# A change to a kernel

A Trainium2 kernel in Tile. Each change is traced through the code before it is run; then its result is given, and at the end why.

## The inputs

From the reference program:

~~~python
kernel_name = 'mk_decoder_preln_d1_seqx_r4_c10cc1'
~~~

The reference program's inputs, by name, type and shape:

~~~text
x: float32 [2, 512, 1024]
pos_BxS: int32 [2, 512]
ctx_1024: float32 [2, 1024, 256]
L0_attn_q_weight: float32 [1024, 1024]
L0_attn_q_scale: float32 [1024]
L0_attn_k_weight: float32 [256, 1024]
L0_attn_k_scale: float32 [256]
L0_attn_v_weight: float32 [256, 1024]
L0_attn_v_scale: float32 [256]
L0_attn_o_weight: float32 [1024, 1024]
L0_attn_o_scale: float32 [1024]
L0_xattn_attn_read_w: float32 [256, 3, 4]
L0_xattn_attn_read_g: float32 [768]
L0_xattn_attn_read_b: float32 [768]
L0_xattn_qkv_w: float32 [3, 256, 256]
L0_xattn_attn_wod_w: float32 [264, 256]
L0_xattn_attn_wab_w: float32 [112, 256]
L0_xattn_attn_wab_b: float32 [112]
L0_xattn_attn_du_w: float32 [256, 8]
L0_xattn_attn_du_b: float32 [256]
L0_xattn_mlp_read_w: float32 [256, 2, 4]
L0_xattn_mlp_read_g: float32 [512]
L0_xattn_mlp_read_b: float32 [512]
L0_xattn_mlp_wod_w: float32 [264, 1024]
L0_xattn_mlp_wab_w: float32 [112, 1024]
L0_xattn_mlp_wab_b: float32 [112]
L0_xattn_mlp_du_w: float32 [256, 8]
L0_xattn_mlp_du_b: float32 [256]
L0_ffn_gate: float32 [8, 16]
L0_ffn_kernel: float32 [1024, 1024]
L0_ffn_bias: float32 [1024]
L0_ffn_lora_A: float32 [16, 32, 1024]
L0_ffn_lora_B: float32 [16, 1024, 32]
L0_ffn_lora_A_shared: float32 [32, 1024]
L0_ffn_lora_B_shared: float32 [1024, 32]
~~~

## The kernel

This version passes the check below. Parts that the changes do not touch are left out, as marked.

~~~python
import math
from contextlib import ExitStack
import numpy as np
import concourse.bass as bass
import concourse.tile as tile
from concourse import mybir
from concourse.masks import make_identity
from concourse._compat import with_exitstack
F32 = mybir.dt.float32
BF16 = mybir.dt.bfloat16
I32 = mybir.dt.int32
AF = mybir.ActivationFunctionType
ALU = mybir.AluOpType
AX = mybir.AxisListType
P = 128
NB = 2
S = 512
NT = S // P
D = 1024
ND = D // P
H = 256
NOUT = H + 112 + 8
EPS = 1e-5
TWO_PI = 2.0 * math.pi
def _head_bits(v, bits):
    m, e = math.frexp(v)
# ... lines 27 to 51 stand in the diff
        e = ctx.enter_context
        self.cp = e(tc.tile_pool(name="const", bufs=1))
        self.sb = e(tc.tile_pool(name="sb", bufs=1))
        self.ps = e(tc.tile_pool(name="ps", bufs=1, space=bass.MemoryType.PSUM))
        dram = e(tc.tile_pool(name="dram", bufs=1, space=bass.MemoryType.DRAM))
        self.kept = [[dram.tile([P, D], F32, name=f"kept{b}{q}") for q in range(NT)] for b in range(NB)]
        self.turn = 0
        self.n = 0
    def _name(self, what):
# ... lines 61 to 71 stand in the diff
        return self.sb.tile(shape, F32, tag=tag, name=self._name(tag), bufs=bufs)
    def const(self, shape, what, dtype=F32, tag=None):
        return self.cp.tile(shape, dtype, tag=tag or what, name=what)
    def bank(self, shape, dtype=F32):
# ... lines 76 to 97 stand in the diff
        self.tc.keep_in_program_order(self.nc.sync.dma_start(out=dst, in_=src))
    def exp_and_log(self):
        self.tc.keep_in_program_order(
            self.nc.scalar.preload_act_table_set("natural_log_exp_and_others")
        )
    def constants(self):
        nc = self.nc
        self.ident = self.const([P, P], "ident")
        make_identity(nc, self.ident)
        self.ident16 = self.const([P, P], "ident16", BF16)
        nc.vector.tensor_copy(self.ident16, self.ident)
        self.ones = self.const([P, P], "ones")
        nc.gpsimd.memset(self.ones, 1.0)
        self.ones16 = self.const([P, P], "ones16", BF16)
# ... lines 112 to 121 left out
        self.parts = [self.const([P, NT, 4, 32], f"parts{i}", BF16) for i in range(2)]
# ... lines 123 to 128 left out
        nc.vector.tensor_reduce(
            self.eye, self.ident.rearrange("p (j r) -> p r j", j=4), AX.X, ALU.add
        )
    def nan_to_num(self, dst, y):
        nc = self.nc
        m = self.row(list(y.shape), I32)
        nc.gpsimd.tensor_scalar(m, y, 0.0, 0.0, ALU.mult, ALU.is_equal)
        nc.gpsimd.tensor_scalar(dst, y, 1e6, -1e6, ALU.min, ALU.max)
        nc.vector.scalar_tensor_tensor(dst, y, 0.0, dst, ALU.max, ALU.min)
        nc.vector.copy_predicated(dst, m, y)
    def statistics(self, parts, n=1):
        nc = self.nc
        mv = self.small([P, n, 2], f"mv{n}")
        for o in range(n):
# ... lines 143 to 163 stand in the diff
            self.evacuate(dst[:, 4 * g : 4 * g + 4, :], self.transposes(src, g))
    def addends(self, d, src):
        nc = self.nc
        rest = self.row(list(src.shape))
        nc.scalar.copy(d[0], src)
        nc.vector.tensor_tensor(rest, src, d[0], ALU.subtract)
        nc.scalar.copy(d[1], rest)
        nc.gpsimd.tensor_tensor(d[2], rest, d[1], ALU.subtract)
# ... lines 172 to 178 stand in the diff
    def maxima(self, q, k, causal, done, before):
        nc = self.nc
        mx = self.small([P, NT, 4], "mx")
        for qt in range(NT):
            nk = (qt + 1) * P if causal else S
            s = self.scores(
                lambda j: q(j, qt * P, (qt + 1) * P), lambda j: k(j, 0, nk), slice(0, nk), not causal
            )
# ... lines 187 to 193 stand in the diff
            yield nk / 512 * 1.1 + 0.1
            t = next(before, None)
            if t is not None:
                yield t
        parts = self.parts[self.flip]
        self.flip = 1 - self.flip
        rest = self.small([P, NT, 4], "rest")
        nc.vector.tensor_scalar(parts[:, :, :, 0], mx, -1.0, None, ALU.mult)
        nc.vector.scalar_tensor_tensor(rest, mx, -1.0, parts[:, :, :, 0], ALU.mult, ALU.subtract)
        nc.vector.tensor_copy(parts[:, :, :, 1], rest)
        nc.vector.tensor_tensor(parts[:, :, :, 2], rest, parts[:, :, :, 1], ALU.subtract)
# ... lines 205 to 211 stand in the diff
            yield 0.4
        return turned()
    def attend(self, dst, q, k, v, shift, scale, causal, before):
        nc = self.nc
        out = self.bank([P, S])
        def probabilities(kt):
            q0 = kt * P if causal else 0
            s = self.scores(
                lambda j: k(j, kt * P, (kt + 1) * P), lambda j: q(j, q0, S), slice(q0, S), False
# ... lines 221 to 233 stand in the diff
            for pr in range(2):
                nc.scalar.activation(p[:, 2 * pr : 2 * pr + 2, q0:], s[pr][:, :, q0:], AF.Exp, scale=scale)
            return p
        width = [1 - kt / NT if causal else 1 for kt in range(NT)]
        p = probabilities(0)
        yield 1.6
        for kt in range(NT):
            if kt + 1 < NT:
                later = probabilities(kt + 1)
# ... lines 243 to 258 stand in the diff
        nc.scalar.copy(av, out)
        return self.finish(dst, av, None if causal else held)
    def finish(self, dst, av, added):
        nc = self.nc
        yield 0.0
        if added is None:
            sums, at = av, 16
# ... lines 266 to 272 stand in the diff
            nc.scalar.copy(sums, t)
# ... lines 274 to 280 stand in the diff
        )
        wide = self.row([P, NT, 4, 32])
        nc.vector.tensor_copy(wide, inv.unsqueeze(3).to_broadcast([P, NT, 4, 32]))
# ... lines 284 to 290 stand in the diff
        yield 0.5
    def binary_weights(self, w, dst, chunk, first):
        nc = self.nc
# ... lines 294 to 332 stand in the diff
        kv = self.slab([P, 2, 2, S])
        v = kv[:, 1].rearrange("p a (c d) -> p (a c) d", d=H)
        self.qkv[b] = (qs, kv, v)
        def features(dst, cols, col):
            t = self.bank([P, S])
            yield from self.accumulating(
                t, [(cols(i), xt[n][:, i, :]) for i in range(ND) for n in range(3)], 0.217
            )
            y = self.row([P, S])
            nc.scalar.activation(y, t, AF.Copy, scale=self.cs[:, col : col + 1])
            self.nan_to_num(dst, y)
        wq, wkv = w
        for c in range(2):
            yield from features(kv[:, 0, c, :], lambda i: wkv[:, i, c * P : (c + 1) * P], 8 + c)
        for q0 in range(0, NT, 2):
            t = self.bank([P, 2, H])
            for q in (q0, q0 + 1):
                yield from self.accumulating(
                    t[:, q - q0, :],
                    [(xt[n][:, i, q * P : (q + 1) * P], wkv[:, i, H:]) for i in range(ND) for n in range(3)],
                    0.11,
                )
            y = self.row([P, 2 * H])
            nc.vector.tensor_tensor(
                y.rearrange("p (a b) -> p a b", a=2), t,
                self.cv.unsqueeze(1).to_broadcast([P, 2, H]), ALU.mult,
            )
            self.nan_to_num(v[:, q0 : q0 + 2, :].rearrange("p a b -> p (a b)"), y)
        for c in range(8):
            yield from features(
                qs[c // 4][:, c % 4, :], lambda i: wq[c // 4][:, i, (c % 4) * P : (c % 4 + 1) * P], c
            )
# ... lines 365 to 375 left out
    def maxima_1(self, b):
        self.shifts[b] = []
        later = self.group(b, 0)
        left = iter(())
        for g in range(8):
            q, k, _ = later
            if g < 7:
                later = self.group(b, g + 1)
            left = yield from self.maxima(q, k, False, self.shifts[b], left)
        yield from left
    def attention_1(self, b):
        nc = self.nc
        at = [self.slab([P, ND, S], BF16) for _ in range(3)]
        self.at[b] = at
        later = self.group(b, 0)
        left = iter(())
        for g in range(8):
            def normalised(av, inv, g=g):
                nc.vector.tensor_tensor(av, av, inv, ALU.mult)
                self.addends([d[:, g, :] for d in at], av)
            q, k, v = later
            if g < 7:
                later = self.group(b, g + 1)
            left = yield from self.attend(
                normalised, q, k, v, self.shifts[b][g], 1.0 / math.sqrt(32.0), False, left
            )
# ... lines 402 to 420 stand in the diff
                yield from self.accumulating(
                    t,
                    [(at[n][:, i, q * P : (q + 1) * P], self.wo[h][:, i, :]) for i in range(ND) for n in range(3)],
                    0.217,
                )
                y = self.row([P, 512])
# ... lines 427 to 435 stand in the diff
        nc, a = self.nc, self.a
        T = NB * NT
        pos = self.const([P, T], "pos", I32)
        self.load(pos, a["pos"])
        work = self.page([P, D])
        used = 0
        def taken(*shape):
            nonlocal used
            n = math.prod(shape)
            used += n
            t = work[:, used - n : used]
            return t if len(shape) == 1 else t.rearrange("p (a b) -> p a b", b=shape[1])
# ... lines 448 to 458 left out
        N = T * 8
# ... lines 460 to 465 left out
        parts = taken(3, N)
        n = taken(3, N)
        high, low = n[:, 0, :], n[:, 1, :]
# ... lines 469 to 501 left out
    def rotation_table(self, b):
        nc = self.nc
        toks = slice(b * NT, (b + 1) * NT)
        sin, cos, neg = (self.sincos[:, i, :].rearrange("p (t f) -> p t f", f=8)[:, toks, :] for i in range(3))
        table = self.slab([P, 3, S])
        for kind, rows in enumerate(((cos, cos, neg, sin), (cos, cos, cos, cos), (neg, sin, neg, sin))):
            pat = self.row([P, NT, 4, 4, 8])
            for i, what in enumerate(rows):
                nc.gpsimd.tensor_copy(pat[:, :, :, i, :], what.unsqueeze(2).to_broadcast([P, NT, 4, 8]))
            pat = pat.rearrange("p t s i f -> p (t s i f)")
            self.evacuate(table[:, kind, :].rearrange("p (t n) -> p t n", n=P), self.transposes(pat, 0))
            yield 0.5
        self.table[b] = table
# ... lines 515 to 542 stand in the diff
                o = dst(c)[:, q * P : (q + 1) * P]
                if self.turn % 2:
                    nc.vector.tensor_scalar(
                        o, t[:, i, :], gb[:, 0, c : c + 1], gb[:, 1, c : c + 1], ALU.mult, ALU.add
                    )
                else:
                    nc.scalar.activation(
                        o, t[:, i, :], AF.Identity, scale=gb[:, 0, c : c + 1], bias=gb[:, 1, c : c + 1]
                    )
            yield 0.12 * m
    def state_weights(self):
        a = self.a
        self.wr1 = self.const([P, 8, 96], "read1", tag="read")
        self.load(self.wr1, a["read1"])
        self.gb1 = self.const([P, 2, 6], "gain1")
        self.load(self.gb1, a["gain1"])
    def state_inputs(self, b):
# ... lines 560 to 573 stand in the diff
        v = self.slab([P, NT, 512])
        for kind, (y, dst) in enumerate(((ys[0], qq), (ys[1], kk), (ys[1], None))):
            w = self.page([P, 2, 512])
            self.load(w, self.a["proj"][:, kind])
            for g in range(4):
                t = self.bank([P, S])
                self.accumulate(t, [(w[:, i, g * P : (g + 1) * P], y[:, i, :]) for i in range(2)])
                to = self.row([P, S]) if dst is None else dst[:, g, :]
                nc.vector.tensor_tensor(to, t, table[:, kind, :], ALU.mult)
                if dst is None:
                    nc.gpsimd.tensor_tensor(kk[:, g, :], kk[:, g, :], to, ALU.add)
                yield 1.7
        w = self.page([P, 2, 512])
# ... lines 587 to 601 left out
    def maxima_2(self, b):
        self.shifts[b] = []
        left = iter(())
        for g in range(4):
            q, k, _ = self.state[b][g]
            left = yield from self.maxima(q, k, True, self.shifts[b], left)
        yield from left
    def attention_2(self, b):
        at = self.slab([P, 4, S])
        self.at[b] = at
        left = iter(())
        for g in range(4):
            q, k, v = self.state[b][g]
            left = yield from self.attend(
                lambda av, inv, g=g: self.nc.vector.tensor_tensor(at[:, g, :], av, inv, ALU.mult),
                q, k, v, self.shifts[b][g], 0.25, True, left,
            )
        yield from left
    def write_weights(self, n, nk):
        a = self.a
        w = [self.slab([P, 4, NOUT]) for _ in range(nk // 4)]
        for i, t in enumerate(w):
            self.load(t, a[f"write{n}"][:, 4 * i : 4 * i + 4])
        if n not in self.small_weights:
            bias = self.const([P, 112], f"bias{n}")
            self.load(bias, a[f"bias{n}"].partition_broadcast(P))
            du = self.const([9, H], f"du{n}")
            self.load(du, a[f"du{n}"])
            self.small_weights[n] = bias, du
        return w, *self.small_weights[n]
    def write_all(self, b, y, nk, weights):
        nc = self.nc
        w, bias, du = weights
        t = self.bank([8, S])
        yield from self.accumulating(t, [(w[i // 4][:, i % 4, H + 112 :], y(i)) for i in range(nk)], 0.856, 2)
        low = self.row([9, S])
        nc.gpsimd.memset(low, 1.0)
        nc.vector.tensor_copy(low[0:8, :], t)
        for q in range(NT):
            toks = slice(q * P, (q + 1) * P)
            t = self.bank([P, 512])
            yield from self.accumulating(
# ... lines 644 to 650 stand in the diff
            nc.scalar.copy(z[:, :H], td)
            nc.vector.tensor_tensor(z[:, H:], t[:, H : H + 48], bias[:, :48], ALU.add)
            nc.vector.tensor_tensor(o[:, H:], t[:, H + 48 : H + 112], bias[:, 48:], ALU.add)
            yield 0.5
            e = self.row([P, H + 48])
            u = self.row([P, H + 48])
            nc.vector.scalar_tensor_tensor(e, z, -1.0, z, ALU.mult, ALU.min)
            nc.scalar.activation(e, e, AF.Exp)
            nc.vector.tensor_scalar(u, e, 1.0, None, ALU.add)
            nc.vector.scalar_tensor_tensor(e, u, -1.0, e, ALU.add, ALU.subtract)
            nc.scalar.activation(u, u, AF.Ln)
            nc.gpsimd.tensor_tensor(u, u, e, ALU.subtract)
            nc.vector.scalar_tensor_tensor(z, z, 0.0, u, ALU.max, ALU.add)
            g = self.small([P, 48], "g")
            nc.vector.tensor_scalar(g, z[:, H:], EPS, None, ALU.add)
            nc.vector.reciprocal(g, g)
            nc.vector.tensor_tensor(g, g, o[:, H : H + 48], ALU.mult)
            self.write(self.tokens(b, q), z[:, :H], z[:, H:], o[:, :H], g, o[:, H + 48 :])
    def write(self, hs, delta, spa, out, g, bskip):
# ... lines 670 to 683 left out
        nc.vector.scalar_tensor_tensor(
# ... lines 685 to 689 left out
            ALU.mult,
        )
        nc.gpsimd.tensor_tensor(n3, n3, out.unsqueeze(2).to_broadcast([P, H, 3]), ALU.mult)
        nc.vector.tensor_tensor(m3, m3, hs[:, :, 0:3], ALU.mult)
        nc.vector.tensor_tensor(hs[:, :, 0:3], m3, n3, ALU.subtract)
        k = self.row([P, H])
        nc.gpsimd.tensor_tensor(
            k.rearrange("p (s r) -> p s r", s=16),
            delta.rearrange("p (s r) -> p s r", s=16),
            bskip.unsqueeze(1).to_broadcast([P, 16, 16]),
            ALU.mult,
        )
        nc.gpsimd.tensor_tensor(k, k, out, ALU.mult)
# ... lines 703 to 713 stand in the diff
        self.load(self.wr2, a["read2"])
        self.gb2 = self.const([P, 2, 4], "gain2")
        self.load(self.gb2, a["gain2"])
# ... lines 717 to 739 stand in the diff
        nc = self.nc
        mt = self.mt[b]
        if b == 0:
            self.w2 = self.write_weights(2, ND)
        yield from self.write_all(b, lambda i: mt[i // 4][:, i % 4, :], ND, self.w2)
        for q in range(NT):
            xs = self.tokens(b, q)
            kept = self.page([P, D])
            self.load(kept, self.kept[b][q][:, :])
            nc.gpsimd.tensor_tensor(xs, xs, kept, ALU.add)
    def factors(self):
        nc, a = self.nc, self.a
        gate = self.const([P, 4, 8], "gate")
# ... lines 753 to 780 left out
        for b in range(2):
            for h in range(2):
# ... lines 783 to 790 left out
                self.evacuate(self.be[:, b, h * 512 : (h + 1) * 512], t)
                yield 3.4
    def dense_weights(self):
        nc, a = self.nc, self.a
        sa = self.page([P, D])
        self.load(sa, a["shared_A"])
        sbt = self.page([P, D])
        self.load(sbt, a["shared_B"])
        self.wk = []
        for h in range(2):
            for g in range(2):
# ... lines 802 to 813 stand in the diff
        self.load(self.bias, a["bias"].partition_broadcast(P))
# ... lines 815 to 832 stand in the diff
                )
        axe = self.row([P, P])
        nc.vector.tensor_copy(axe, t)
        yield 3.6
        for q in range(NT):
            toks = slice(q * P, (q + 1) * P)
            slot = slice(32 * q, 32 * q + 32)
            t = self.pair()
            for h in range(2):
                cols = slice(h * 512, (h + 1) * 512)
                yield from self.accumulating(
                    t[:, h, :],
                    [(xt[i // 4][:, i % 4, toks], self.wk[2 * h + i // 4][:, i % 4, :]) for i in range(ND)]
                    + [(axe[slot, :], self.be[slot, b, cols])],
                    0.86, 3,
                )
            y = self.page([P, D])
            nc.vector.tensor_tensor(
                y.rearrange("p (h n) -> p h n", h=2), t, self.tokens(b, q).rearrange("p (h n) -> p h n", h=2), ALU.add
            )
            self.load(self.out[b * S + q * P : b * S + (q + 1) * P, :], y)
    def build(self):
        a = self.a
# ... lines 856 to 903 stand in the diff
    Kernel(ctx, tc, a, out).build()
def _columns(v):
    return v.reshape(-1, P).T
def _rows(w):
    return w.reshape(-1, P, w.shape[1]).transpose(1, 0, 2)
def _read_blocks(w):
    o = w.shape[1]
    blocks = np.zeros((8, 32, 4, o, 32), w.dtype)
# ... lines 912 to 914 left out
def _slots(w, order):
    halves = w.reshape(16, 2, 8, H)
# ... lines 917 to 928 left out
def _layout(inputs):
    g = {k: np.asarray(v) for k, v in inputs.items()}
    at, xa, ff = "L0_attn_", "L0_xattn_", "L0_ffn_"
# ... lines 932 to 967 left out
def kernel(**inputs):
# ... lines 969 to 971 left out
    arrays, args = {}, {}
    for name, v in _layout(inputs).items():
        arrays[f"in_{name}_dram"] = v
        args[name] = nc.dram_tensor(
# ... lines 976 to 982 left out
~~~

## The check

Each version is built for the chip and then run in the instruction-level simulator with its race detector on. The run must end, and the outputs must be finite and agree with the reference within bounds. A version can fail by a data race, a semaphore race, a deadlock, NaN or inf, wrong values, a read of memory that it has not written, or a refusal by the build. The simulator fills memory that was never written with NaN and refuses most reads of bytes that still belong to an earlier tile. Tile gives a tile its slot at its first write; tiles of one tag take their slots in the order in which the code first writes them, while other ready work may be reordered; a deadlock over slots is found when the kernel is built.

## Change 1, to the kernel above

~~~diff
--- before.py
+++ after.py
@@ -27,25 +27,46 @@
     return math.ldexp(math.trunc(m * 2.0**bits), e - bits)
 def _centred(v):
     return v - TWO_PI * round(v / TWO_PI)
-def weave(main, side, share):
+def beside(main, side, share):
     due = 0.0
     for t in main:
+        yield t
         due += t * share
         while side is not None and due > 0:
             t = next(side, None)
             if t is None:
                 side = None
             else:
+                yield t
                 due -= t
     if side is not None:
-        run(side)
-def run(*streams):
-    for stream in streams:
-        for _ in stream:
-            pass
+        yield from side
+def until(stream, spent):
+    while spent > 0:
+        t = next(stream)
+        spent -= t
+        yield t
+def weave(main, side, share):
+    run(beside(main, side, share))
+def run(stream):
+    for _ in stream:
+        pass
 def chain(*streams):
     for stream in streams:
         yield from stream
+def staggered(streams, behind=1):
+    waiting, going = list(streams), []
+    turn = 0
+    while waiting or going:
+        if waiting and turn % behind == 0:
+            going.append(waiting.pop(0))
+        turn += 1
+        for stream in list(going):
+            t = next(stream, None)
+            if t is None:
+                going.remove(stream)
+            else:
+                yield t
 class Kernel:
     def __init__(self, ctx, tc, a, out):
         self.tc, self.nc, self.a, self.out = tc, tc.nc, a, out
@@ -61,11 +82,11 @@
         self.n += 1
         return f"{what}_{self.n}"
     def slab(self, shape, dtype=F32):
-        return self.sb.tile(shape, dtype, tag="slab", name=self._name("slab"), bufs=13)
-    def probs(self, shape):
-        return self.sb.tile(shape, F32, tag="probs", name=self._name("probs"), bufs=4)
+        return self.sb.tile(shape, dtype, tag="slab", name=self._name("slab"), bufs=12)
+    def probs(self, shape, dtype=F32):
+        return self.sb.tile(shape, dtype, tag="probs", name=self._name("probs"), bufs=4)
     def page(self, shape):
-        return self.sb.tile(shape, F32, tag="page", name=self._name("page"), bufs=6)
+        return self.sb.tile(shape, F32, tag="page", name=self._name("page"), bufs=8)
     def row(self, shape, dtype=F32):
         return self.sb.tile(shape, dtype, tag="row", name=self._name("row"), bufs=10)
     def small(self, shape, tag, bufs=4):
@@ -76,22 +97,24 @@
         return self.ps.tile(shape, dtype, tag="bank", name=self._name("bank"), bufs=2)
     def pair(self):
         return self.ps.tile([P, 2, 512], F32, tag="pair", name=self._name("pair"), bufs=3)
-    def evacuate(self, dst, src):
+    def mm(self, *args, **kw):
+        self.tc.keep_in_program_order(self.nc.tensor.matmul(*args, **kw))
+    def turn_block(self, dst, src, ident):
+        self.tc.keep_in_program_order(self.nc.tensor.transpose(dst, src, ident))
+    def evacuate(self, dst, src, by=None):
         self.turn += 1
-        if self.turn % 2:
+        if by == "vector" or by is None and self.turn % 2:
             self.nc.vector.tensor_copy(dst, src)
         else:
             self.nc.scalar.copy(dst, src)
-    def accumulate(self, dst, pairs, pinned=False):
+    def accumulate(self, dst, pairs):
         last = len(pairs) - 1
         for i, (l, r) in enumerate(pairs):
-            m = self.nc.tensor.matmul(dst, lhsT=l, rhs=r, start=i == 0, stop=i == last)
-            if pinned and i == 0:
-                self.tc.keep_in_program_order(m)
+            self.mm(dst, lhsT=l, rhs=r, start=i == 0, stop=i == last)
     def accumulating(self, dst, pairs, each, step=8):
         last = len(pairs) - 1
         for i, (l, r) in enumerate(pairs):
-            self.nc.tensor.matmul(dst, lhsT=l, rhs=r, start=i == 0, stop=i == last)
+            self.mm(dst, lhsT=l, rhs=r, start=i == 0, stop=i == last)
             if (i + 1) % step == 0 or i == last:
                 yield each * (i % step + 1)
     def load(self, dst, src):
@@ -143,21 +166,20 @@
             st = self.small([P, 2, 6], "st")
             for i, piece in enumerate(parts[o]):
                 nc.vector.bn_stats(st[:, i, :], piece)
-            nc.vector.bn_aggr(mv[:, o, :], st)
+            nc.vector.bn_aggr(mv[:, o, :], st[:, : len(parts[o])])
         r = self.small([P, n], f"rstd{n}")
         nc.scalar.activation(r, mv[:, :, 1], AF.Ln, bias=self.eps)
         nc.scalar.activation(r, r, AF.Exp, scale=-0.5)
         return mv, r
     def normalised(self, x):
         mv, r = self.statistics([[x[:, :512], x[:, 512:]]])
-        xn = self.page([P, D])
-        self.nc.vector.tensor_scalar(xn, x, mv[:, 0, 0:1], r, ALU.subtract, ALU.mult)
-        return xn, mv, r
+        self.nc.vector.tensor_scalar(x, x, mv[:, 0, 0:1], r, ALU.subtract, ALU.mult)
+        return mv, r
     def transposes(self, src, g):
         t = self.bank([P, 4, P])
         for i in range(4):
             c = 4 * g + i
-            self.nc.tensor.transpose(t[:, i, :], src[:, c * P : (c + 1) * P], self.ident)
+            self.turn_block(t[:, i, :], src[:, c * P : (c + 1) * P], self.ident)
         return t
     def transposed(self, dst, src):
         for g in range(2):
@@ -172,7 +194,7 @@
     def scores(self, lhs, rhs, width, stop):
         s = [self.pair() for _ in range(2)]
         for j in (2, 0, 1, 3):
-            self.nc.tensor.matmul(
+            self.mm(
                 s[j // 2][:, j % 2, width], lhsT=lhs(j), rhs=rhs(j), start=True, stop=stop
             )
         return s
@@ -187,7 +209,7 @@
             for pr in range(2):
                 if causal:
                     for jj in range(2):
-                        nc.tensor.matmul(
+                        self.mm(
                             s[pr][:, jj, qt * P : nk], lhsT=self.ident16, rhs=self.late[0], start=False, stop=True
                         )
                 nc.vector.tensor_reduce(mx[:, qt, 2 * pr : 2 * pr + 2], s[pr][:, :, :nk], AX.X, ALU.max)
@@ -205,7 +227,7 @@
         def turned():
             t = self.bank([P, NT, P], BF16)
             for qt in range(NT):
-                nc.tensor.transpose(t[:, qt, :], parts[:, qt].rearrange("p j i -> p (j i)"), self.ident16)
+                self.turn_block(t[:, qt, :], parts[:, qt].rearrange("p j i -> p (j i)"), self.ident16)
             shift = self.sb.tile([P, S], BF16, tag="shift", name=self._name("shift"), bufs=8)
             nc.scalar.copy(shift, t.rearrange("p a b -> p (a b)"))
             done.append(shift)
@@ -221,13 +243,13 @@
             )
             for j in range(4):
                 if causal:
-                    nc.tensor.matmul(
+                    self.mm(
                         s[j // 2][:, j % 2, q0 : q0 + P], lhsT=self.ident16, rhs=self.late[1],
                         start=False, stop=False,
                     )
             for j in range(4):
                 r = slice(32 * j, 32 * j + 3)
-                nc.tensor.matmul(
+                self.mm(
                     s[j // 2][:, j % 2, q0:], lhsT=self.ones16[r, :], rhs=shift[r, q0:], start=False, stop=True
                 )
             p = self.probs([P, 4, S])
@@ -243,16 +265,16 @@
                 yield 1.6 * width[kt + 1]
             q0 = kt * P if causal else 0
             for j in range(4):
-                nc.tensor.matmul(
+                self.mm(
                     out[32 * j : 32 * j + 32, q0:], lhsT=v(kt, j), rhs=p[:, j, q0:],
                     start=kt == 0, stop=kt == NT - 1,
                 )
+            yield 1.1 * width[kt]
+            t = next(before, None)
             if not causal and kt:
                 nc.vector.tensor_tensor(p, held, p, ALU.add)
             held = p
-            yield 1.1 * width[kt]
             p = later
-            t = next(before, None)
             if t is not None:
                 yield t
         av = self.row([P, S])
@@ -266,7 +288,7 @@
         else:
             t = self.bank([P, S])
             for j in range(4):
-                nc.tensor.matmul(
+                self.mm(
                     t[32 * j : 32 * j + 32, :], lhsT=self.ones[:, :32], rhs=added[:, j, :], start=True, stop=True
                 )
             sums, at = self.row([P, S]), 0
@@ -274,7 +296,7 @@
             yield 1.1
         t = self.bank([P, S])
         for qt in range(NT):
-            nc.tensor.transpose(t[:, qt * P : (qt + 1) * P], sums[:, qt * P : (qt + 1) * P], self.ident)
+            self.turn_block(t[:, qt * P : (qt + 1) * P], sums[:, qt * P : (qt + 1) * P], self.ident)
         inv = self.small([P, NT, 4], "inv")
         nc.vector.reciprocal(
             inv, t.rearrange("p (a j i) -> p a j i", a=NT, i=32)[:, :, :, at]
@@ -284,7 +306,7 @@
         yield 0.5
         t = self.bank([P, S])
         for qt in range(NT):
-            nc.tensor.transpose(
+            self.turn_block(
                 t[:, qt * P : (qt + 1) * P], wide[:, qt].rearrange("p j i -> p (j i)"), self.ident
             )
         dst(av, t)
@@ -294,39 +316,45 @@
         col = slice(first + chunk, first + chunk + 1)
         wn = self.page([P, D])
         self.load(wn, w[chunk * P : (chunk + 1) * P, :])
-        nc.vector.tensor_reduce(self.mean[:, col], wn, AX.X, ALU.add, apply_absolute_value=True)
+        if first == 12:
+            ab = self.row([P, D], BF16)
+            nc.scalar.activation(ab, wn, AF.Abs, accum_out=self.mean[:, col])
+        else:
+            nc.vector.tensor_reduce(self.mean[:, col], wn, AX.X, ALU.add, apply_absolute_value=True)
         nc.vector.tensor_scalar(self.mean[:, col], self.mean[:, col], 1.0 / D, 1e-8, ALU.mult, ALU.max)
         inv = self.small([P, 1], "inv_mean")
         nc.vector.reciprocal(inv, self.mean[:, col])
         sg = self.row([P, D], BF16)
         nc.scalar.activation(sg, wn, AF.Sign, scale=inv)
         nc.vector.tensor_tensor(self.cs[:, col], self.mean[:, col], self.wscale[:, col], ALU.mult)
+        yield 0.3
         t = self.bank([P, ND, P], BF16)
         for i in range(ND):
-            nc.tensor.transpose(t[:, i, :], sg[:, i * P : (i + 1) * P], self.ident16)
-        self.evacuate(dst, t)
+            self.turn_block(t[:, i, :], sg[:, i * P : (i + 1) * P], self.ident16)
+        self.evacuate(dst, t, by="scalar" if first == 12 else None)
+        yield 0.6
     def scale_rows(self, dst, first, n):
-        nc = self.nc
         for g in range(0, n, 4):
             m = min(4, n - g)
             t = self.bank([P, 4, P])
             for i in range(m):
                 dg = self.row([P, P])
                 c = first + g + i
-                nc.vector.tensor_scalar(dg, self.ident, self.cs[:, c : c + 1], None, ALU.mult)
-                nc.tensor.matmul(t[:, i, :], lhsT=self.ones, rhs=dg, start=True, stop=True)
+                self.nc.vector.tensor_scalar(dg, self.ident, self.cs[:, c : c + 1], None, ALU.mult)
+                self.mm(t[:, i, :], lhsT=self.ones, rhs=dg, start=True, stop=True)
             self.evacuate(dst[:, g * P : (g + m) * P], t[:, :m, :].rearrange("p a b -> p (a b)"))
-    def split_inputs(self, b):
-        xt = [self.slab([P, ND, S], BF16) for _ in range(3)]
-        for q in range(NT):
+            yield 0.3 * m
+    def split_inputs(self, b, xt):
+        def tile_of(q):
             x = self.page([P, D])
             self.load(x, self.a["x"][b * S + q * P : b * S + (q + 1) * P, :])
-            xn, _, _ = self.normalised(x)
+            self.normalised(x)
+            yield 0.5
             for g in range(2):
-                t = self.transposes(xn, g)
+                t = self.transposes(x, g)
                 self.addends([d[:, 4 * g : 4 * g + 4, q * P : (q + 1) * P] for d in xt], t)
-            yield 1.1
-        return xt
+                yield 0.5
+        return staggered([tile_of(q) for q in range(NT)])
     def projections(self, b, xt, w):
         nc = self.nc
         qs = [self.slab([P, 4, S]) for _ in range(2)]
@@ -402,19 +430,20 @@
         yield from left
     def output_weights(self):
         self.wo = [self.slab([P, ND, 512], BF16) for _ in range(2)]
-        for c in range(8):
-            self.binary_weights(self.a["o_weight"], self.wo[c // 4][:, :, (c % 4) * P : (c % 4 + 1) * P], c, 12)
-            yield 0.8
+        yield from staggered(
+            [
+                self.binary_weights(self.a["o_weight"], self.wo[c // 4][:, :, (c % 4) * P : (c % 4 + 1) * P], c, 12)
+                for c in range(8)
+            ]
+        )
         self.co = self.const([P, D], "co")
-        self.scale_rows(self.co, 12, 8)
-        yield 2.0
+        yield from self.scale_rows(self.co, 12, 8)
     def output_1(self, b):
         nc = self.nc
         at = self.at[b]
-        self.x[b] = [self.slab([P, 2, D]) for _ in range(2)]
         for q in range(NT):
-            self.load(self.tokens(b, q), self.a["x"][b * S + q * P : b * S + (q + 1) * P, :])
-        for q in range(NT):
+            x = self.page([P, D])
+            self.load(x, self.a["x"][b * S + q * P : b * S + (q + 1) * P, :])
             for h in range(2):
                 cols = slice(h * 512, (h + 1) * 512)
                 t = self.bank([P, 512])
@@ -427,9 +456,8 @@
                 nc.vector.tensor_tensor(y, t, self.co[:, cols], ALU.mult)
                 clean = self.row([P, 512])
                 self.nan_to_num(clean, y)
-                xs = self.tokens(b, q)[:, cols]
-                nc.gpsimd.tensor_tensor(xs, xs, clean, ALU.add)
-            self.load(self.kept[b][q][:, :], self.tokens(b, q))
+                nc.gpsimd.tensor_tensor(x[:, cols], x[:, cols], clean, ALU.add)
+            self.load(self.kept[b][q][:, :], x)
     def tokens(self, b, q):
         return self.x[b][q // 2][:, q % 2, :]
     def rotations(self):
@@ -515,28 +543,35 @@
     def read(self, x, w, gb, nout, dst, q):
         nc = self.nc
         xt = self.page([P, ND, P])
-        self.transposed(xt, x)
-        yield 1.0
+        for g in range(2):
+            self.evacuate(xt[:, 4 * g : 4 * g + 4, :], self.transposes(x, g))
+            yield 0.5
         n = nout * 32
-        t = self.pair()
-        for c in range(8):
-            at = c % 4 * n
-            nc.tensor.matmul(t[:, c // 4, at : at + n], lhsT=xt[:, c, :], rhs=w[:, c, :], start=True, stop=True)
-        ts = [t[:, h, : 4 * n].rearrange("p (c o h) -> p c o h", c=4, o=nout) for h in range(2)]
-        mv, rstd = self.statistics([[t[:, :, o, :] for t in ts] for o in range(nout)], nout)
-        yield 2.2
         yn = self.page([P, nout, 2, 4, 32])
+        for h in range(2):
+            t = self.bank([P, 4, nout, 32])
+            for c in range(4):
+                self.mm(
+                    t[:, c].rearrange("p o h -> p (o h)"), lhsT=xt[:, 4 * h + c, :], rhs=w[:, 4 * h + c, :],
+                    start=True, stop=True,
+                )
+            for o in range(nout):
+                self.evacuate(yn[:, o, h], t[:, :, o, :])
+            yield n / 128 * 1.0
+        rows = [yn[:, o].rearrange("p a c h -> p (a c h)") for o in range(nout)]
+        mv, rstd = self.statistics([[r] for r in rows], nout)
         for o in range(nout):
-            for h in range(2):
-                nc.vector.tensor_scalar(
-                    yn[:, o, h], ts[h][:, :, o, :], mv[:, o, 0:1], rstd[:, o : o + 1], ALU.subtract, ALU.mult
-                )
+            nc.vector.tensor_scalar(
+                rows[o], rows[o], mv[:, o, 0:1], rstd[:, o : o + 1], ALU.subtract, ALU.mult
+            )
+        yield 0.5
+        yield 0.5
         yn = yn.rearrange("p o a c h -> p (o a c h)")
         for g in range(0, 2 * nout, 4):
             m = min(4, 2 * nout - g)
             t = self.bank([P, 4, P])
             for i in range(m):
-                nc.tensor.transpose(t[:, i, :], yn[:, (g + i) * P : (g + i + 1) * P], self.ident)
+                self.turn_block(t[:, i, :], yn[:, (g + i) * P : (g + i + 1) * P], self.ident)
             for i in range(m):
                 c = g + i
                 self.turn += 1
@@ -560,14 +595,18 @@
         nc = self.nc
         yield from self.rotation_table(b)
         ys = [self.page([P, 2, S]) for _ in range(3)]
-        self.norm[b] = []
-        for q in range(NT):
-            xn, mv, r = self.normalised(self.tokens(b, q))
+        self.norm[b] = {}
+        def tile_of(q):
+            x = self.page([P, D])
+            self.load(x, self.kept[b][q][:, :])
+            mv, r = self.normalised(x)
             keep = self.small([P, 2], "norm", bufs=8)
             nc.vector.tensor_copy(keep[:, 1:2], r)
             nc.vector.tensor_scalar(keep[:, 0:1], mv[:, 0, 0:1], r, -1.0, ALU.mult, ALU.mult)
-            self.norm[b].append(keep)
-            yield from self.read(xn, self.wr1, self.gb1, 3, lambda c: ys[c // 2][:, c % 2, :], q)
+            self.norm[b][q] = keep
+            yield 0.5
+            yield from self.read(x, self.wr1, self.gb1, 3, lambda c: ys[c // 2][:, c % 2, :], q)
+        yield from staggered([tile_of(q) for q in range(NT)], 4)
         table = self.table[b]
         qq = self.slab([P, 4, S])
         kk = self.slab([P, 4, S])
@@ -644,7 +683,7 @@
                 t[:, : H + 112], [(y(i)[:, toks], w[i // 4][:, i % 4, : H + 112]) for i in range(nk)], 0.62, 4
             )
             td = self.bank([P, H])
-            nc.tensor.matmul(td, lhsT=low[:, toks], rhs=du, start=True, stop=True)
+            self.mm(td, lhsT=low[:, toks], rhs=du, start=True, stop=True)
             z = self.row([P, H + 48])
             o = self.row([P, H + 64])
             nc.scalar.copy(o[:, :H], t[:, :H])
@@ -703,11 +742,14 @@
         nc.gpsimd.tensor_tensor(hs[:, :, 3], hs[:, :, 3], k, ALU.add)
     def write_1(self, b):
         nc = self.nc
+        self.x[b] = [self.slab([P, 2, D]) for _ in range(2)]
+        weights = self.write_weights(1, 4)
         for q in range(NT):
             keep = self.norm[b][q]
             xs = self.tokens(b, q)
+            self.load(xs, self.kept[b][q][:, :])
             nc.scalar.activation(xs, xs, AF.Identity, scale=keep[:, 1:2], bias=keep[:, 0:1])
-        yield from self.write_all(b, lambda i: self.at[b][:, i, :], 4, self.write_weights(1, 4))
+        yield from self.write_all(b, lambda i: self.at[b][:, i, :], 4, weights)
     def mlp_weights(self):
         a = self.a
         self.wr2 = self.const([P, 8, 64], "read2", tag="read")
@@ -717,23 +759,27 @@
     def mlp_inputs(self, b):
         if b == 0:
             self.mlp_weights()
-        gu = self.gu[b] = self.slab([P, 4, S])
-        for q in range(NT):
-            yield from self.read(self.tokens(b, q), self.wr2, self.gb2, 2, lambda c: gu[:, c, :], q)
+        gu = self.gu[b] = [self.page([P, 2, S]) for _ in range(2)]
+        yield from staggered(
+            [
+                self.read(self.tokens(b, q), self.wr2, self.gb2, 2, lambda c: gu[c // 2][:, c % 2, :], q)
+                for q in range(NT)
+            ],
+            4,
+        )
     def mlp(self, b):
         nc = self.nc
         gu = self.gu[b]
-        mt = self.mt[b] = [self.slab([P, 4, S]) for _ in range(2)]
+        mt = self.mt[b] = [(self.slab if b else self.probs)([P, 4, S]) for _ in range(2)]
         for c in range(ND):
             cx = self.row([P, 4, P])
             self.load(cx, self.a["ctx"][:, :, c * P : (c + 1) * P])
-            tg = self.bank([P, S])
-            self.accumulate(tg, [(cx[:, i, :], gu[:, i, :]) for i in range(2)], pinned=True)
-            tu = self.bank([P, S])
-            self.accumulate(tu, [(cx[:, 2 + i, :], gu[:, 2 + i, :]) for i in range(2)])
+            t = self.pair()
+            for h in range(2):
+                self.accumulate(t[:, h, :], [(cx[:, 2 * h + i, :], gu[h][:, i, :]) for i in range(2)])
             sg = self.row([P, S])
-            nc.scalar.activation(sg, tg, AF.Silu)
-            nc.vector.tensor_tensor(mt[c // 4][:, c % 4, :], tu, sg, ALU.mult)
+            nc.scalar.activation(sg, t[:, 0, :], AF.Silu)
+            nc.vector.tensor_tensor(mt[c // 4][:, c % 4, :], t[:, 1, :], sg, ALU.mult)
             yield 3.4
         self.exp_and_log()
     def write_2(self, b):
@@ -802,12 +848,16 @@
                 cols = slice(h * 512, (h + 1) * 512)
                 w = self.probs([P, 4, 512])
                 self.load(w, a["kernel"][g * 512 : (g + 1) * 512, cols].rearrange("(i p) o -> p i o", p=P))
+                t = [self.pair() for _ in range(2)]
                 for j in range(4):
                     r = slice(32 * j, 32 * j + 32)
                     i = 4 * g + j
-                    t = self.bank([P, 512])
-                    nc.tensor.matmul(t, lhsT=sa[r, i * P : (i + 1) * P], rhs=sbt[r, cols], start=True, stop=True)
-                    nc.vector.tensor_tensor(w[:, j, :], t, w[:, j, :], ALU.add)
+                    self.mm(
+                        t[j // 2][:, j % 2, :], lhsT=sa[r, i * P : (i + 1) * P], rhs=sbt[r, cols], start=True, stop=True
+                    )
+                for k in range(2):
+                    wp = w[:, 2 * k : 2 * k + 2, :]
+                    nc.vector.tensor_tensor(wp, t[k], wp, ALU.add)
                 self.wk.append(w)
                 yield 1.8
         self.bias = self.page([P, D])
@@ -815,18 +865,22 @@
     def dense(self, b):
         nc = self.nc
         xt = [self.slab([P, 4, S]) for _ in range(2)]
-        for q in range(NT):
+        def tile_of(q):
             xs = self.tokens(b, q)
-            xn, _, _ = self.normalised(xs)
+            mv, r = self.statistics([[xs[:, :512], xs[:, 512:]]])
+            xn = self.page([P, D])
+            nc.vector.tensor_scalar(xn, xs, mv[:, 0, 0:1], r, ALU.subtract, ALU.mult)
+            nc.gpsimd.tensor_tensor(xs, xs, self.bias, ALU.add)
+            yield 0.5
             for g in range(2):
                 self.evacuate(xt[g][:, :, q * P : (q + 1) * P], self.transposes(xn, g))
-            nc.gpsimd.tensor_tensor(xs, xs, self.bias, ALU.add)
-            yield 1.0
+                yield 0.5
+        yield from staggered([tile_of(q) for q in range(NT)])
         t = self.bank([P, P])
         for i in range(ND):
             for q in range(NT):
                 r = (NT * b + q) * 32
-                nc.tensor.matmul(
+                self.mm(
                     t[32 * q : 32 * q + 32, :],
                     lhsT=self.ae[:, i, r : r + 32], rhs=xt[i // 4][:, i % 4, q * P : (q + 1) * P],
                     start=i == 0, stop=i == ND - 1,
@@ -856,48 +910,51 @@
         self.small_weights = {}
         self.qkv, self.shifts, self.at, self.x = {}, {}, {}, {}
         self.table, self.norm, self.state, self.mt, self.gu = {}, {}, {}, {}, {}
+        self.rotations()
+        self.exp_and_log()
         self.constants()
-        self.exp_and_log()
         self.wscale = self.const([P, 20], "wscale")
         self.load(self.wscale, a["w_scales"])
         self.mean = self.const([P, 20], "mean")
         self.cs = self.const([P, 20], "cs")
-        xt = {}
-        def inputs(b):
-            xt[b] = yield from self.split_inputs(b)
-        run(inputs(0))
+        xt = [[make([P, ND, S], BF16) for _ in range(3)] for make in (self.slab, self.probs)]
         wkv = self.slab([P, ND, 512], BF16)
-        for n, first, at in (("k_weight", 8, 0), ("v_weight", 10, H)):
-            for c in range(2):
+        wq = [self.slab([P, ND, 512], BF16) for _ in range(2)]
+        self.cv = self.const([P, H], "cv")
+        keys = staggered(
+            [
                 self.binary_weights(a[n], wkv[:, :, at + c * P : at + (c + 1) * P], c, first)
-        self.cv = self.const([P, H], "cv")
-        self.scale_rows(self.cv, 10, 2)
-        wq = [self.slab([P, ND, 512], BF16) for _ in range(2)]
-        for c in range(8):
-            self.binary_weights(a["q_weight"], wq[c // 4][:, :, (c % 4) * P : (c % 4 + 1) * P], c, 0)
+                for n, first, at in (("k_weight", 8, 0), ("v_weight", 10, H))
+                for c in range(2)
+            ]
+        )
+        queries = staggered(
+            [
+                self.binary_weights(a["q_weight"], wq[c // 4][:, :, (c % 4) * P : (c % 4 + 1) * P], c, 0)
+                for c in range(8)
+            ]
+        )
+        weave(self.split_inputs(0, xt[0]), chain(keys, self.scale_rows(self.cv, 10, 2)), 0.7)
         w = (wq, wkv)
         first = self.projections(0, xt[0], w)
-        def projecting():
-            yield from first
-            yield from inputs(1)
-            yield from self.projections(1, xt[1], w)
-        spent = 0.0
-        while spent < 28.0:
-            spent += next(first)
-        weave(projecting(), self.maxima_1(0), 0.33)
-        weave(self.attention_1(0), self.output_weights(), 0.1)
+        begun = until(first, 28.0)
+        weave(begun, queries, 0.27)
+        weave(
+            chain(first, self.projections(1, xt[1], w)),
+            beside(self.maxima_1(0), chain(self.split_inputs(1, xt[1]), self.output_weights()), 0.35),
+            0.45,
+        )
+        run(self.attention_1(0))
         weave(self.output_1(0), self.maxima_1(1), 0.9)
-        self.rotations()
-        self.exp_and_log()
         self.state_weights()
-        weave(self.attention_1(1), self.state_inputs(0), 0.35)
-        weave(self.output_1(1), self.maxima_2(0), 0.3)
+        weave(self.attention_1(1), self.state_inputs(0), 0.5)
+        weave(self.output_1(1), self.maxima_2(0), 0.35)
         weave(self.attention_2(0), self.state_inputs(1), 1.2)
         weave(chain(self.maxima_2(1), self.factors()), self.write_1(0), 0.3)
         weave(self.attention_2(1), self.mlp_inputs(0), 0.6)
-        weave(self.mlp(0), self.write_1(1), 0.4)
-        weave(self.write_2(0), chain(self.dense_weights(), self.mlp_inputs(1)), 0.8)
-        weave(chain(self.mlp(1), self.write_2(1)), self.dense(0), 1.0)
+        weave(self.mlp(0), self.write_1(1), 0.5)
+        weave(self.write_2(0), self.mlp_inputs(1), 0.8)
+        weave(chain(self.mlp(1), self.write_2(1)), chain(self.dense_weights(), self.dense(0)), 0.8)
         run(self.dense(1))
 @with_exitstack
 def kernel_body(ctx: ExitStack, tc: tile.TileContext, a, out):
~~~

### Trace

1. The diff, in order.
 - `beside`, `until`, `staggered` are new; `weave` becomes `run(beside(...))`.
 - Tags: slab 13→12, page 6→8; `probs` takes a dtype.
 - `mm` and `turn_block` pin every matmul and transpose; `accumulate` and `accumulating` use them.
 - `statistics` aggregates `st[:, : len(parts[o])]`; `normalised` works in place.
 - `attend` moves `next(before, None)` ahead of the add into `p`.
 - `binary_weights` becomes a generator; for `first == 12` it sums with `AF.Abs` and `accum_out`. `scale_rows` becomes a generator.
 - `split_inputs(b, xt)` returns four staggered tile streams.
 - `output_1` keeps its tokens in a page; `write_1` reloads from `kept`.
 - `read` uses banks and normalises in SBUF.
 - `state_inputs`, `mlp_inputs` and `dense` are staggered. `gu` becomes two pages, `mt[0]` two probs; `mlp` and `dense_weights` use pairs.
 - `build`: `rotations` moves first, `xt[1]` lives in probs, and the weaves are rearranged.

2. Slab count in emission order. Start: xt[0] 3, `wkv` 1, `wq` 2, batch 0's `qs` and `kv` 3, which is 9; `wo` adds 2, giving 11. In `projections(1)` xt[0] is finished: 3 + 3 + 3 + 2 = 11. In `attention_1(0)`: `at` 3, two qkv sets 6, `wo` 2, which is 11. In `attention_1(1)` beside `state_inputs(0)`: 3 + 3 + 2 + (table, `qq`, `kk`, `v`) 4 = 12. The limit is 12, so the printed lines fit. Lines 365-375 and 587-601 are left out.

3. Probs, four slots of 8 KiB. `[P, ND, S]` in BF16 is 8·512·2 = 8192 bytes, the same as `[P, 4, S]` in F32. xt[1] takes 3 and is last read in `projections(1)`, before `run(self.attention_1(0))`. In `attend`, at kt=1, the previous `held`, p0, p1 and p2 make 4; finish then consumes `added`, and the add `nc.vector.tensor_tensor(p, held, p, ALU.add)` frees p0. `mt[0]` has 2 in `mlp(0)`, and `dense_weights` takes 4 only after `write_2(0)` is emitted. No slot cycle there.

4. PSUM. `attend` holds `out` across yields and the side streams hold one bank, always evacuated before a yield: 2 of 2. `dense_weights` takes 2 pairs without a yield, beside `mlp`'s one pair that is also not held across a yield. `read`'s `[P, 4, nout, 32]` is at most 4·96·4 = 1536 bytes, inside one 2 KiB bank. Each block has one matmul with `start=True`; the Trainium skill's page on PSUM says the flag clears bits over the bank, not data, so the earlier blocks stand.

5. Do the queries arrive before `first` reads them? `until(first, 28.0)`: two k features at 24·0.217 = 5.208 make 10.416; v is 4·24·0.11 = 10.56; together 20.976. The q features yield 8·0.217 = 1.736: after four 27.92, after five 29.656, where it stops. At 20.976, the queries have had 0.27·20.976 = 5.66. Chunk c is complete near 0.9(c+1), so chunks 0 and 1 exist in time, and `beside` drains the rest before `first` resumes. This closes.

6. The next weave is where a read moved. Before, `projecting` held `yield from inputs(1)` in front of `self.projections(1, xt[1], w)`, so the code order was fixed. Now the main stream is `chain(first, self.projections(1, xt[1], w))`, and the writers of xt[1] are in the side: `beside(self.maxima_1(0), chain(self.split_inputs(1, xt[1]), self.output_weights()), 0.35)`, with share 0.45. Does the side finish writing xt[1] before main reads it? Only the yield budgets order the two.

7. The budget. `first` totals 20.976 + 8·5.208 = 62.64; 62.64 − 29.656 leaves 32.98. The side therefore receives 0.45·32.98 = 14.84 units before `projections(1)` starts, plus an overshoot of at most one yield, about 1.2. `beside` yields both its main's and its side's units, so M units of maxima carry 0.35·M of `split_inputs(1)`: 1.35·M ≈ 14.84, M ≈ 11, giving 3.85 units of splitting. The maxima cannot be exhausted: 8 groups of 4 trips at `nk / 512 * 1.1 + 0.1` = 1.2 are 38.4 units, so its closing `yield from side` is not reached.

8. The splitting in items of 0.5. Each tile yields three times; staggered order: t0 load, t0 g0, t1 load, t0 g1, t1 g0, t2 load, t1 g1, t2 g0, t3 load, t2 g1, t3 g0, t3 g1. That is 12 items and 6 units. 3.85 units give 8 items, the last t2 g0. Allowing 1.2 of overshoot, M stays below about 12, where 0.35·12 = 4.2 gives 9 items, the load of t3. Item 11, the first that writes tile 3's columns, needs 0.35·M above 5.0, M above 14.3, and so roughly 19 side units. The budget is 16 at most.

9. What main reads then. `features` has `[(cols(i), xt[n][:, i, :]) for i in range(ND) for n in range(3)]`, with all 512 token columns. The first eight matmuls of `projections(1)` are emitted before its first yield and cover i = 0 to 2. Columns 384:512 for those i are written by `self.addends([d[:, 4 * g : 4 * g + 4, q * P : (q + 1) * P] for d in xt], t)` with q=3, g=0, which is emitted later. Could dependency tracking repair this? It takes accesses in code order: the later write can only be made to wait for the earlier read. Pinning through `mm` does not move the write up either.

10. What those bytes hold. xt[1] is the first user of the probs tag among the printed lines, so columns 384:512 have never been written. The tile already has its slot from q=0, so its address exists and the matmul reads fill. `nan_to_num` in `features` could hide the NaN in the outputs, but batch 1's keys for the last token tile would still be computed from unwritten memory.

11. Remaining places. `maxima_1(0)` trails the q features: each feature's 2.34 side units give about 1.7 of maxima, against 4.8 per group. `write_1` loads `kept` after `output_1` stored it. `rotations` before `constants` depends on left-out lines. The accumulated sum goes into the F32 `self.mean`.

12. Weighing: the read of unwritten xt[1] columns follows from generator arithmetic at build, independent of any schedule, and outranks the unseen lines. The forecast is a read of never-written memory in batch 1's first key projection, with NaN as the way it might otherwise show.

Verdict before the run: it reads memory that it has not written, or goes out of bounds (chance of passing: 10 in 100).

### Result

The version read memory that it had not written, or went out of bounds.

~~~text
RuntimeError: Attempt to read data for sbuf tensor probs_5_154 (id: 25) accessed memory that's partially uninitialized
~~~

## Trying a fix

Step 9 of the trace found this fault. The partially uninitialized `probs_5_154` is likely one of the three xt[1] tiles, the first users of tag probs, whose last token columns `features` reads first. Projecting batch 1 must wait in code order for the whole of `split_inputs(1, xt[1])`.

~~~diff
--- before.py
+++ after.py
@@ -940,7 +940,8 @@
         begun = until(first, 28.0)
         weave(begun, queries, 0.27)
+        splitting = self.split_inputs(1, xt[1])
         weave(
-            chain(first, self.projections(1, xt[1], w)),
-            beside(self.maxima_1(0), chain(self.split_inputs(1, xt[1]), self.output_weights()), 0.35),
+            chain(first, splitting, self.projections(1, xt[1], w)),
+            beside(self.maxima_1(0), chain(splitting, self.output_weights()), 0.35),
             0.45,
         )
~~~

Both chains advance one generator, so the side still splits early and the main stream drains the remainder before `projections(1)`; no budget matters. Neither resumes it while it runs. `wo` may start sooner: 9 slabs plus 2 is 11, the next takes the twelfth, and later ones reuse finished xt[0]. Splitting holds no bank across a yield. The main risk is a later fault in the rearranged weaves that the stopped run never reached. Chance of passing: 77 in 100.

The patched version passed the check.

The run confirms that draining `splitting` in the main chain before `projections(1)` cures the read; no chip ran the patched version. The order added is needed, as the first key feature reads all 512 token columns. Given up is only the emission of leftover splitting beside `projections(1)`. The printed lines show no other place to mend. The name fits too: among the printed lines `rotations` takes name 1 for its page and xt[0] takes 2 to 4 for its slabs, so name 5 is `xt[1][0]`, the first xt[1] tile that `features` reads. Only a name taken in left-out lines could change that count.

## Why change 1 failed

Code order decides the case: a read is ordered only after writes that the code emits before it. Before the change, `yield from inputs(1)` stood ahead of `self.projections(1, xt[1], w)` in one stream and protected the read, whatever the shares of the weave were.

A chip would be harmed too (not run): the later write can only wait for the earlier read, so batch 1's keys would be computed from leftover bytes.

The trace in hindsight. The forecast was right. Steps 6 to 9 decided it and hold: the lost code order, the 3.85 units against 12 items, and the write of tile q=3 emitted after the first matmul. Recounted, 27.92 and 29.656, the item order, and item 11's need of roughly 19 side units against at most 16 all hold.

Step 10 understates the reach: by the same budget item 10 is also late, so tile q=2 lacks its g=1 blocks when the first key feature reaches them. Its remark that `nan_to_num` could hide the NaN was not tested, since the failing run stopped at the read.

The slab and bank counts in steps 2 to 4 and the `rotations` remark in step 11 rest partly on left-out lines. The patched version keeps those parts of the change and passed, so they brought no second fault.

To carry over. When a change moves a tile's writers from the reader's own generator into a stream woven beside it, add up the yield budgets to see whether each write is emitted before the first read of its bytes, or find the drain that forces it.
